# A change to a kernel

A Trainium2 kernel in raw Bass. Each change is traced through the code before it is run; then its result is given, and at the end why.

## The inputs

The reference program's inputs, by name, type and shape:

~~~text
x: float32 [16, 256, 128]
ctx_1024: float32 [16, 64, 128]
mask_BxSxS2_bf1: bool [16, 256, 64]
mask_BxS2_bf1: bool [16, 64]
L0_xattn_Wq: float32 [128, 128]
L0_xattn_Wkv: float32 [128, 256]
L0_xattn_Wo: float32 [128, 128]
L0_ffn_w_gate: float32 [384, 128]
L0_ffn_w_up: float32 [384, 128]
L0_ffn_w_down: float32 [128, 384]
L1_xattn_Wq: float32 [128, 128]
L1_xattn_bq: float32 [128]
L1_xattn_Wk: float32 [128, 128]
L1_xattn_bk: float32 [128]
L1_xattn_Wv: float32 [128, 128]
L1_xattn_bv: float32 [128]
L1_xattn_Wo: float32 [128, 128]
L1_xattn_bo: float32 [128]
L1_ffn_expert_sel: float32 [16, 128]
L1_ffn_keys: float32 [16, 128, 32]
L1_ffn_values: float32 [16, 32, 128]
L1_ffn_route_scale: float32 [1]
L2_xattn_Wq: float32 [128, 128]
L2_xattn_bq: float32 [128]
L2_xattn_Wkv: float32 [128, 256]
L2_xattn_bkv: float32 [256]
L2_xattn_Wo: float32 [128, 128]
L2_xattn_bo: float32 [128]
L2_ffn_Wg: float32 [128, 512]
L2_ffn_bg: float32 [512]
L2_ffn_Wu: float32 [128, 512]
L2_ffn_bu: float32 [512]
L2_ffn_Wd: float32 [512, 128]
L2_ffn_bd: float32 [128]
L2_ffn_Wq: float32 [128, 512]
L2_ffn_keys: float32 [4, 64, 2, 64]
L2_ffn_down_embed: float32 [512, 128]
L2_ffn_up_embed: float32 [512, 128]
L3_xattn_wq_w: float32 [128, 128]
L3_xattn_wk_w: float32 [128, 128]
L3_xattn_wv_w: float32 [128, 128]
L3_xattn_dense_w: float32 [128, 128]
L3_xattn_wq_b: float32 [128]
L3_xattn_wk_b: float32 [128]
L3_xattn_wv_b: float32 [128]
L3_xattn_dense_b: float32 [128]
L3_ffn_gate_w: float32 [8, 128]
L3_ffn_gate_bias: float32 [8]
L3_ffn_w1: float32 [8, 128, 128]
L3_ffn_w3: float32 [8, 128, 128]
L3_ffn_w2: float32 [8, 128, 128]
L3_ffn_sw1: float32 [256, 128]
L3_ffn_sw3: float32 [256, 128]
L3_ffn_sw2: float32 [128, 256]
~~~

## The kernel

This version passes the check below. Parts that the changes do not touch are left out, as marked.

~~~python
from contextlib import ExitStack
import concourse.bass as bass
import numpy as np
from concourse import mybir
F32 = mybir.dt.float32
BF16 = mybir.dt.bfloat16
U8 = mybir.dt.uint8
I16 = mybir.dt.int16
U16 = mybir.dt.uint16
ALU = mybir.AluOpType
ACT = mybir.ActivationFunctionType
AX = mybir.AxisListType
ds = bass.ds
P = 128
B, SQ, SK, D = 16, 256, 64, 128
N_TILES = B * SQ // P
N_GROUPS = N_TILES // 4
GT = 4
GN = GT * P
# ... lines 20 to 28 left out
MOE1_E, MOE1_H, MOE1_K = 16, 32, 4
# ... lines 30 to 32 left out
E3 = 8
TOPK3 = 2
# ... lines 35 to 53 left out
def build(nc, dram):
    with ExitStack() as ctx:
# ... lines 56 to 58 left out
        def S(name):
            if name not in sems:
                sems[name] = ctx.enter_context(nc.semaphore(name))
            return sems[name]
        X = sb("X", [P, N_TILES, D])
        stats = sb("stats", [P, N_TILES, 6])
        W = {}
        pack_sb = {}
        big = sb("big", [P, 2 * N_GROUPS * NC0 * GN])
        HALF = N_GROUPS * NC0 * GN
# ... lines 69 to 88 left out
        gbias3 = sb("gbias3", [P, E3])
        rscale = sb("rscale", [P, 1])
        lnw = sb("lnw", [P, 10, N_TILES])
        hrow = sb("hrow", [P, 2, GN])
        hT = sb("hT", [P, 2, GN])
        qs = sb("qs", [P, 32])
        UP = big[:, 0:HALF].rearrange("p (g n) -> p g n", g=N_GROUPS)
        GATE = big[:, HALF:2 * HALF].rearrange("p (g n) -> p g n", g=N_GROUPS)
        class Carve:
            def __init__(self, limit=2 * HALF):
                self.at, self.limit = 0, limit
# ... lines 100 to 106 left out
        def bank(i):
            return psum[:, i, :]
        def tile_of(A, t):
            return A[:, ds(t, 1), :].rearrange("p a b -> p (a b)")
        def per_group(eng, body, first=0):
            with eng.Fori(0, N_GROUPS // 2 - 1) as k:
                for j in range(2):
                    body(2 * k + j, j, False)
            for g in (N_GROUPS - 2, N_GROUPS - 1):
                body(g, g % 2, g == N_GROUPS - 1)
        def groups2(eng, body):
            with eng.Fori(0, N_GROUPS // 2 - 1) as k:
                for j in range(2):
                    body(2 * k + j, j, True, True)
            body(N_GROUPS - 2, 0, True, False)
            body(N_GROUPS - 1, 1, False, False)
# ... lines 123 to 134 stand in the diff
        def at(s, name):
            return sum(count(x, name) for x in SUB[:SUB.index(s)])
        def settle(eng):
            eng.sem_inc(S("settled"), 1)
# ... lines 139 to 142 left out
                eng.wait_ge(chain, counter[0])
            return step
# ... lines 145 to 155 stand in the diff
            dve.tensor_tensor(diff, me, mo, ALU.subtract).then_inc(ln, 1)
            dve.scalar_tensor_tensor(out=var, in0=ve, scalar=D * LN_EPS, in1=vo, op0=ALU.add, op1=ALU.add).then_inc(ln, 1)
            dve.tensor_tensor(mn, me, mo, ALU.add).then_inc(ln, 1)
            dve.wait_ge(ln, n + 1)
            dve.scalar_tensor_tensor(out=sq, in0=diff, scalar=0.25, in1=diff, op0=ALU.mult, op1=ALU.mult).then_inc(ln, 1)
            dve.wait_ge(ln, n + 3)
            dve.tensor_scalar(mn, mn, 0.5, None, ALU.mult).then_inc(ln, 1)
# ... lines 163 to 168 stand in the diff
            dve.scalar_tensor_tensor(out=e, in0=e, scalar=-0.5, in1=var, op0=ALU.mult, op1=ALU.mult).then_inc(ln, 1)
            dve.wait_ge(ln, n + 7)
            dve.scalar_tensor_tensor(out=rs, in0=e, scalar=1.5, in1=y, op0=ALU.add, op1=ALU.mult).then_inc(ln, 1)
# ... lines 172 to 185 stand in the diff
                ins = dve.tensor_scalar(hrow[:, j, t * P:(t + 1) * P], tile_of(X, 4 * g + t),
                                        mean[:, ds(4 * g + t, 1)], rstd[:, ds(4 * g + t, 1)],
                                        ALU.subtract, ALU.mult)
            ins.then_inc(sem(s, "normed"), 1)
        def turn(pe, s, g, j, bank_free=None):
            pe.wait_ge(sem(s, "normed"), at(s, "normed") + g + 1)
            if bank_free is not None:
                pe.wait_ge(*bank_free)
            for t in range(GT):
                ins = pe.transpose(bank(0)[:, t * P:(t + 1) * P], hrow[:, j, t * P:(t + 1) * P], ident)
            ins.then_inc(sem(s, "turned"), 1)
        def take_turned(act, s, g, j):
            act.wait_ge(sem(s, "turned"), at(s, "turned") + g + 1 + 2)
            act.activation(hT[:, j, :], bank(0), ACT.Copy).then_inc(sem(s, "hT"), 1)
        def residual(dve, s, g, src, last_sub, ready):
            dve.wait_ge(*ready)
            if s in HAS_ROW:
                dve.wait_ge(sem(s, "biased"), at(s, "biased") + g + 1)
            xg = X[:, ds(4 * g, 4), :]
            dve.tensor_tensor(xg, xg, src.rearrange("p (t n) -> p t n", t=GT), ALU.add).then_inc(sem(s, "res"), 1)
            tail_stats(dve, s, g, last_sub)
        def tail_stats(dve, s, g, last_sub):
            if not last_sub:
                dve.wait_ge(sem(s, "res"), at(s, "res") + g + 1 + 1)
                for t in range(GT):
                    dve.bn_stats(tile_of(stats, 4 * g + t), tile_of(X, 4 * g + t)).then_inc(sem(s, "bn"), 1)
# ... lines 212 to 219 stand in the diff
            pool.wait_ge(S("rows"), 1)
            with pool.Fori(0, N_GROUPS) as g:
                pool.wait_ge(sem(s, "normed"), at(s, "normed") + g + 1)
                xg = X[:, ds(4 * g, 4), :]
                pool.tensor_tensor(xg, xg, row.unsqueeze(1).to_broadcast([P, GT, P]), ALU.add)\
                    .then_inc(sem(s, "biased"), 1)
# ... lines 226 to 245 left out
        class Heads:
            def __init__(self, s, scale, rope, keys):
                self.s, self.scale, self.rope, self.keys = s, scale, rope, keys
                self.ahead = 4 if rope else 3
                a = Carve()
                self.kbd = a.take(B * 256).rearrange("p (b n) -> p b n", b=B)
                self.kbd16 = a.take(B * 512, BF16).rearrange("p (b u n) -> p b u n", b=B, u=2)
                self.V2 = a.take(B * P).rearrange("p (b n) -> p b n", b=B)
                self.vw = [a.take(256) for _ in range(2)]
                self.pt = [a.take(2048) for _ in range(2)]
                self.qT = [a.take(256) for _ in range(self.ahead)]
                self.q16 = [a.take(256, BF16) for _ in range(2)]
                self.nm = [a.take(256) for _ in range(2)]
                self.nmT = [a.take(256, BF16) for _ in range(2)]
                self.oT = [a.take(256) for _ in range(2)]
                self.rz = a.take(256)
                if rope:
                    self.kT, self.t1, self.t2 = a.take(B * SK), a.take(512), a.take(512)
                    self.qe, self.qse = [a.take(256) for _ in range(2)], [a.take(256) for _ in range(2)]
                if keys:
                    self.km16, self.kmT = a.take(B * SK, BF16), a.take(B)
        heads = {
# ... lines 268 to 271 left out
        def query_taken(L, n):
            return (S("att_qe"), n) if L.rope else (hs("q16"), hat(L.s, "q16") + n)
        def heads_pool(pool, L):
            s = L.s
            pool.wait_ge(S("rows"), 1)
            pool.wait_ge(sem(s, "go"), at(s, "go") + 1)
# ... lines 278 to 281 left out
                pool.wait_ge(sem(s, "normed"), at(s, "normed") + g + 1)
                xg = X[:, ds(4 * g, 4), :]
                pool.tensor_tensor(xg, xg, row.unsqueeze(1).to_broadcast([P, GT, P]), ALU.add)\
                    .then_inc(sem(s, "biased"), 1)
# ... lines 286 to 317 left out
            else:
                for g in range(N_GROUPS):
# ... lines 320 to 326 stand in the diff
            pe.wait_ge(sem(s, "go"), at(s, "go") + 1)
            def K(i):
# ... lines 329 to 344 left out
                pe.wait_ge(sem(s, "hT"), at(s, "hT") + b // 2 + 1)
# ... lines 346 to 416 left out
                    pe.wait_ge(sem(s, "res"), at(s, "res") + b // 2 + 1)
# ... lines 418 to 445 left out
            for b in range(B + 2):
# ... lines 447 to 454 left out
                if b + L.ahead < B:
                    Q(b + L.ahead)
                if b + 2 < B:
# ... lines 458 to 467 stand in the diff
                act.activation(L.V2[:, 4 * i:4 * i + 4, :].rearrange("p b n -> p (b n)"), bank(5), ACT.Copy)\
                    .then_inc(hs("v"), 1)
            def keys16(i):
                act.wait_ge(hs("k"), hat(s, "k") + 4 * i + 4)
                act.activation(L.kbd16[:, 8 * i:8 * i + 8, 1, :], L.kbd[:, 8 * i:8 * i + 8, :], ACT.Copy,
                               scale=W["umask"][:, 1:2]).then_inc(hs("ka"), 1)
# ... lines 474 to 500 left out
            def exp(b, half):
# ... lines 502 to 504 left out
                act.activation(L.pt[b % 2][:, 1024 * half:1024 * half + 1024],
                               psum[:, 1 + 2 * half:3 + 2 * half, :].rearrange("p c n -> p (c n)"), ACT.Exp,
                               bias=L.kmT[:, b:b + 1] if L.keys else 0.0, scale=L.scale).then_inc(hs("pt"), 1)
            def norm_half(b):
# ... lines 509 to 512 left out
                    act.wait_ge(sem(s, "turned"), at(s, "turned") + g + 1)
                for t in (2, 3) if hf else (0, 1):
                    ins = act.activation(hrow[:, g % 2, t * P:(t + 1) * P], tile_of(X, 4 * g + t), ACT.Identity,
                                         scale=rstd[:, ds(4 * g + t, 1)], bias=shifted[:, ds(4 * g + t, 1)])
                if hf:
                    ins.then_inc(sem(s, "normed"), 1)
# ... lines 519 to 546 left out
            for b in range(B):
# ... lines 548 to 552 left out
                if b + L.ahead < B:
                    takeQ(b + L.ahead)
                if L.rope and b + 3 < B:
                    rotated16(b + 3)
# ... lines 557 to 564 stand in the diff
            def keys(i):
# ... lines 566 to 599 left out
            def res(g):
                residual(dve, s, g, bank(7), False, (hs("o_ps"), hat(s, "o_ps") + 2 * g + 2))
            normalise(dve, s, 0, 0)
            if L.keys:
                dve.wait_ge(S("ld_kmask"), 32)
                dve.tensor_scalar(L.km16, kmrow_u8[:, :], 1.0, MASKED, ALU.subtract, ALU.mult).then_inc(hs("mask"), 1)
                dve.tensor_scalar(L.kmT, kmT_u8[:, :], 1.0, MASKED, ALU.subtract, ALU.mult).then_inc(hs("mask"), 1)
# ... lines 607 to 613 left out
            for b in range(B + 2):
                if b + 2 < B:
                    mx(b + 2, 0)
                    mx(b + 2, 1)
                if b == 0:
# ... lines 619 to 628 stand in the diff
        vw0 = a0m.take(B * 130).rearrange("p (b h n) -> p b h n", b=B, h=2)
        m16 = a0m.take(N_TILES * P, BF16).rearrange("p (t n) -> p t n", t=N_TILES)
# ... lines 631 to 641 left out
            pe.sem_inc(sem(s, "turned"), 2)
# ... lines 643 to 653 left out
                turn(pe, s, g, g % 2, (sem(s, "hT"), at(s, "hT") + g) if g else None)
            def Q(g):
                pe.wait_ge(sem(s, "hT"), at(s, "hT") + g + 1)
# ... lines 657 to 707 left out
                    pe.wait_ge(sem(s, "res"), at(s, "res") + g + 1)
# ... lines 709 to 741 left out
        def att0_act(act):
            s = "a0"
            def keys(i):
                act.wait_ge(hs("k_ps"), i + 1)
                for h in range(2):
                    act.activation(kbd[:, 8 * i:8 * i + 8, h * SK:(h + 1) * SK],
                                   bank(3 + i).rearrange("p (b k) -> p b k", k=SK), ACT.Copy,
                                   scale=W["kmask64"][:, h:h + 1]).then_inc(hs("k"), 1)
# ... lines 750 to 796 left out
            dve.sem_inc(sem(s, "res"), 1)
# ... lines 798 to 820 left out
                    .then_inc(sem(s, "res"), 1)
# ... lines 822 to 835 left out
            dve.sem_inc(sem(s, "stats"), 1)
# ... lines 837 to 850 left out
            dve.sem_inc(sem(nxt, "go"), 1)
# ... lines 852 to 871 left out
                    pool.wait_ge(sem(s, "ln"), 2 * LN_STEPS)
                pool.wait_ge(sem(s, "turned"), at(s, "turned") + g + 1)
# ... lines 874 to 877 left out
                ins.then_inc(sem(s, "normed"), 1)
# ... lines 879 to 942 left out
        def f0_dve(dve):
# ... lines 944 to 950 left out
            bc = lambda a: a.unsqueeze(1).to_broadcast([P, 2, N_TILES])
# ... lines 952 to 966 left out
                dve.wait_ge(sem(s, "turned"), at(s, "turned") + g + 1)
                dve.tensor_copy(hrow[:, g % 2, :], xq[g % 2]).then_inc(sem(s, "normed"), 1)
# ... lines 969 to 1097 left out
        def f0_pe(pe):
# ... lines 1099 to 1101 left out
                    turn(pe, "f0", g + 1, 1 - g % 2, (sem("f0", "hT"), at("f0", "hT") + g + 1))
                pe.wait_ge(sem("f0", "hT"), at("f0", "hT") + g + 1)
# ... lines 1104 to 1112 left out
            for g in range(N_GROUPS):
                pe.wait_ge(S("f0_oq"), g + 1)
                if g >= 2:
                    pe.wait_ge(sem("f0", "res"), at("f0", "res") + g)
                for t in range(GT):
                    for c in range(NC0):
                        ins = pe.matmul(bank(7 - g % 2)[:, t * P:(t + 1) * P],
                                        prod_f[g % 2][:, c * GN + t * P:c * GN + (t + 1) * P],
# ... lines 1121 to 1144 stand in the diff
                def keys(t):
                    pe.wait_ge(S("f1_hid"), 4 * g + t + 1)
                    pe.matmul(bank(2 + t % 2), hT[:, j, t * P:(t + 1) * P], W["f1_keys"], start=True, stop=True)\
# ... lines 1148 to 1157 left out
                        pe.wait_ge(sem("f1", "res"), at("f1", "res") + g + 1)
# ... lines 1159 to 1174 left out
                tr(3)
                val(2)
# ... lines 1177 to 1190 stand in the diff
                for t in range(GT):
                    act.wait_ge(S("f1_tr"), 4 * g + t + 1)
                    if t >= 2:
# ... lines 1194 to 1228 stand in the diff
                if t >= 2:
                    dve.wait_ge(S("f1_tr"), 4 * g + t - 1)
# ... lines 1231 to 1234 left out
            def res(g):
                residual(dve, s, g, bank(7), False, (S("f1_val"), 4 * g + 4))
            def body(g, j):
                fixed = isinstance(g, int)
                hidden(g, 0)
                hidden(g, 1)
                if not (fixed and g == 0):
                    res(g - 1)
# ... lines 1243 to 1249 stand in the diff
            with dve.Fori(0, 2) as k:
                body(2 * k + 1, 1)
                body(2 * k + 2, 0)
            for g in range(5, N_GROUPS):
                body(g, g % 2)
# ... lines 1255 to 1260 stand in the diff
        ew_all = f2.take(GT * NH2 * 512)
        ew = [ew_all[:, t * NH2 * 512:(t + 1) * NH2 * 512] for t in range(GT)]
        ew_v = ew_all.rearrange("p (t n) -> p t n", t=GT)
        aT = f2.take(4 * 512).rearrange("p (c n) -> p c n", c=4)
# ... lines 1265 to 1283 left out
        def f2_pe(pe):
# ... lines 1285 to 1290 left out
                pe.wait_ge(sem(s, "hT"), at(s, "hT") + G + 1)
# ... lines 1292 to 1303 left out
                    pe.wait_ge(sem(s, "res"), at(s, "res") + g + 1)
# ... lines 1305 to 1309 left out
            def body(g, j, one_more, two_more):
# ... lines 1311 to 1354 left out
        def f2_act(act):
# ... lines 1356 to 1376 left out
            def exps(G, t):
# ... lines 1378 to 1380 left out
                for h in range(NH2):
                    if not (isinstance(G, int) and G == 0 and 4 * t + h < 2):
                        act.wait_ge(S("f2_mw"), 16 * G + 4 * t + h - 1)
                    act.activation(bank(EX_BANK + h % 2), ssum[t][:, h * 512:(h + 1) * 512], ACT.Exp,
                                   bias=shift2[:, t * NH2 + h:t * NH2 + h + 1]).then_inc(S("f2_ew"), 1)
            def norm(g, j):
                act.wait_ge(sem(s, "turned"), at(s, "turned") + g + 1)
                for t in range(GT):
                    ins = act.activation(hrow[:, j, t * P:(t + 1) * P], tile_of(X, 4 * g + t), ACT.Identity,
                                         scale=rstd[:, ds(4 * g + t, 1)], bias=shifted[:, ds(4 * g + t, 1)])
                ins.then_inc(sem(s, "normed"), 1)
# ... lines 1392 to 1400 left out
            def body(g, j, one_more, two_more):
                act.wait_ge(S("f2_pwT"), 4 * g + 1)
                for c in range(4):
                    act.wait_ge(S("f2_g_ps"), 4 * g + c + 1)
                    if c:
                        act.wait_ge(S("f2_aT"), 4 * g + c)
                    act.activation(sl[c % 2], bank(3), ACT.Silu, bias=col("f2_bg%d" % c)).then_inc(S("f2_sl"), 1)
                    act.wait_ge(S("f2_e_ps"), 4 * g + c + 1)
                    act.activation(sgT[:, c, :], bank(5), ACT.Silu).then_inc(S("f2_sg"), 1)
                    if c == 1 and two_more:
                        norm(g + 2, j)
                if one_more:
                    act.preload_act_table_set("natural_log_exp_and_others")
                if two_more:
                    take_turned(act, s, g + 2, j)
                if one_more:
                    logs(g + 1)
                    logz(g + 1)
                for t in range(GT):
                    if one_more:
                        exps(g + 1, t)
                    if two_more:
                        sims(g + 2, t, g + 1)
            groups2(act, body)
        def f2_pool(pool):
# ... lines 1426 to 1443 left out
            def bias(g):
                pool.wait_ge(sem(s, "normed"), at(s, "normed") + g + 1)
                xg = X[:, ds(4 * g, 4), :]
                pool.tensor_tensor(xg, xg, row.unsqueeze(1).to_broadcast([P, GT, P]), ALU.add)\
                    .then_inc(sem(s, "biased"), 1)
# ... lines 1449 to 1465 left out
        def f2_dve(dve):
# ... lines 1467 to 1529 left out
            def body(g, j, one_more, two_more):
                if one_more:
                    top(g + 1, 0)
                for c in range(4):
                    n = 4 * g + c
                    dve.wait_ge(S("f2_sl"), n + 1 + 1)
                    dve.wait_ge(S("f2_u_ps"), n + 1)
                    dve.scalar_tensor_tensor(out=aT[:, c, :], in0=bank(4 + 2 * (c % 2)),
                                             scalar=col("f2_bu%d" % c), in1=sl[c % 2],
                                             op0=ALU.add, op1=ALU.mult).then_inc(S("f2_aT"), 1)
                    if one_more:
                        best(g + 1, c)
                        if c < 3:
                            top(g + 1, c + 1)
                    if c == 1:
                        total(g)
                if one_more:
                    less_best(g + 1)
                    z(g + 1)
                    shift(g + 1)
                for t in range(GT):
                    dve.wait_ge(S("f2_tr"), 4 * g + t + 1)
                    dve.wait_ge(S("f2_sg"), 4 * g + 4 + 1)
                    if t >= 2:
                        dve.wait_ge(S("f2_o_ps"), 4 * g + t - 1)
                    dve.tensor_tensor(pwT[t % 2].rearrange("p (c n) -> p c n", c=4),
                                      bank(6 - 2 * (t % 2)).rearrange("p (c n) -> p c n", c=4),
                                      sgT[:, :, t * P:(t + 1) * P], ALU.mult).then_inc(S("f2_pwT"), 1)
                    if one_more:
                        weigh(g + 1, t)
                residual(dve, s, g, bank(7), False, (S("f2_o_ps"), 4 * g + 4))
            groups2(dve, body)
# ... lines 1562 to 1567 stand in the diff
        s3 = f3.take(GT * 4).rearrange("p (i t) -> p i t", i=4)
# ... lines 1569 to 1586 stand in the diff
                    pe.wait_ge(S("f3_sil"), n + 1)
                    pe.matmul(bank(1 + e % 2), W["f3_w1"][:, e * P:(e + 1) * P], hT[:, j, :], start=True, stop=True)\
                        .then_inc(S("f3_1_ps"), 1)
                    pe.wait_ge(S("f3_hid"), n + 1)
                    pe.matmul(bank(3 + e % 2), W["f3_w3"][:, e * P:(e + 1) * P], hT[:, j, :], start=True, stop=True)\
                        .then_inc(S("f3_3_ps"), 1)
# ... lines 1593 to 1598 stand in the diff
                    for t in range(GT):
# ... lines 1600 to 1607 left out
                for e in range(1, CH3):
                    up(e)
                    down(e - 1)
                    if e == 4 and not last:
                        turn(pe, s, g + 1, 1 - j, (sem("f3", "hT"), at("f3", "hT") + g + 1))
# ... lines 1613 to 1627 stand in the diff
                    act.wait_ge(S("f3_1_ps"), n + 1)
                    act.wait_ge(S("f3_hid"), n + 1)
                    act.activation(sil3[e % 2], bank(1 + e % 2), ACT.Silu).then_inc(S("f3_sil"), 1)
# ... lines 1631 to 1673 stand in the diff
                    dve.wait_ge(S("f3_sil"), n + 1 + 2)
# ... lines 1675 to 1678 left out
                def add(e):
                    n = CH3 * g + e
                    dve.wait_ge(S("f3_y_ps"), n + 1)
                    for t in range(GT):
                        xt = tile_of(X, 4 * g + t)
                        if e:
                            dve.wait_ge(S("f3_x"), 4 * (E3 * g + e - 1) + t + 1)
                        dve.scalar_tensor_tensor(out=xt, in0=bank(5 + e % 2)[:, t * P:(t + 1) * P],
                                                 scalar=gate3[:, t * E3 + e:t * E3 + e + 1], in1=xt,
                                                 op0=ALU.mult, op1=ALU.add).then_inc(S("f3_x"), 1)
                    dve.wait_ge(S("f3_x"), 4 * (E3 * g + e) + 4)
                    dve.sem_inc(S("f3_y"), 1)
                hid(0)
                for e in range(1, CH3):
                    hid(e)
# ... lines 1694 to 1700 stand in the diff
                xg = X[:, ds(4 * g, 4), :]
                dve.tensor_tensor(xg, xg, bank(5).rearrange("p (t n) -> p t n", t=GT), ALU.add)\
                    .then_inc(S("f3_y"), 1)
                dve.wait_ge(S("f3_y"), 9 * g + 9 + 2)
                dve.sem_inc(sem("f3", "res"), 1)
            groups2(dve, body)
        def setup_dve(dve):
            dve.wait_ge(S("ld_const"), 16)
            dve.memset(qs[:, 14:32], 0.0).then_inc(S("cst"), 1)
            dve.memset(qs[:, 13:14], ROUND).then_inc(S("cst"), 1)
# ... lines 1711 to 1715 left out
            dve.sem_inc(sem("a0", "stats"), 1)
# ... lines 1717 to 1722 left out
        def rows_finish_dve(dve):
# ... lines 1724 to 1731 left out
            dve.sem_inc(S("rows"), 1)
            dve.sem_inc(S("f2_simw"), 1)
        def rows_pe(pe):
# ... lines 1735 to 1740 left out
            for c in range(8):
# ... lines 1742 to 1747 stand in the diff
            x_in = dram["x"].rearrange("(t p) d -> p t d", p=P)
            sp.dma_start(X[:, 0:LN0, :], x_in[:, 0:LN0, :]).then_inc(S("ld_x"), 16)
            sp.dma_start(pack_sb["const"][:, :], dram["pack_const"]).then_inc(S("ld_const"), 16)
            sp.dma_start(pack_sb["a0"][:, :], dram["pack_a0"]).then_inc(S("ld_a0"), 16)
            sp.dma_start(ctx_sb[:, :, :].rearrange("p b k -> p (b k)"), dram["ctx"]).then_inc(S("ld_ctx"), 16)
            sp.dma_start(mask_u8[:, :], dram["mask"]).then_inc(S("ld_mask"), 16)
            sp.dma_start(X[:, LN0:N_TILES, :], x_in[:, LN0:N_TILES, :]).then_inc(S("ld_x"), 16)
            sp.dma_start(kmrow_u8[:, :], dram["kmrow"].to_broadcast([P, B * SK])).then_inc(S("ld_kmask"), 16)
            sp.dma_start(kmT_u8[:, :], dram["kmT"]).then_inc(S("ld_kmask"), 16)
            sp.dma_start(pack_sb["f0"][:, :], dram["pack_f0"]).then_inc(S("ld_f0"), 16)
            sp.dma_start(rows_bc[:, :], dram["rows"].to_broadcast([P, 4 * P])).then_inc(S("ld_rows"), 16)
            sp.dma_start(gbias3[:, :], dram["gbias"].to_broadcast([P, E3])).then_inc(S("ld_rows"), 16)
# ... lines 1760 to 1765 left out
            with sp.Fori(0, N_GROUPS) as g:
                sp.wait_ge(sem("f3", "res"), at("f3", "res") + g + 1 + 1)
                sp.dma_start(dram["out"].rearrange("(g t p) d -> p g t d", p=P, t=GT)[:, ds(g, 1)]
                             .rearrange("p a t d -> p (a t) d"), X[:, ds(4 * g, 4), :]).then_inc(S("stored"), 16)
            sp.wait_ge(S("stored"), 16 * N_GROUPS)
        @block.vector
        def _(dve):
            setup_dve(dve)
            for s, nxt in (("a0", "f0"), ("a1", "f1"), ("a2", "f2"), ("a3", "f3")):
                if s == "a0":
                    ln_finish_dve(dve, s)
# ... lines 1777 to 1784 stand in the diff
            act.wait_ge(S("cst"), 3)
            for s, nxt in (("a0", "f0"), ("a1", "f1"), ("a2", "f2"), ("a3", "f3")):
                if s == "a0":
                    ln_finish_act(act, s)
# ... lines 1789 to 1796 stand in the diff
            pe.wait_ge(S("cst"), 3)
            for s, nxt in (("a0", "f0"), ("a1", "f1"), ("a2", "f2"), ("a3", "f3")):
                if s == "a0":
                    att0_pe(pe)
# ... lines 1801 to 1807 stand in the diff
            pool.wait_ge(S("ld_const"), 16)
# ... lines 1809 to 1826 left out
    for n, L in (("q", SQ), ("k", SK)):
# ... lines 1828 to 1903 left out
~~~

## The check

Each version is built for the chip and then run in the instruction-level simulator with its race detector on. The run must end, and the outputs must be finite and agree with the reference within bounds. A version can fail by a data race, a semaphore race, a deadlock, NaN or inf, wrong values, a read of memory that it has not written, or a refusal by the build. The simulator fills memory that was never written with NaN and refuses most reads of bytes that still belong to an earlier tile.

## Change 1, to the kernel above

~~~diff
--- before.py
+++ after.py
@@ -123,12 +123,19 @@
         SUB = ("a0", "f0", "a1", "f1", "a2", "f2", "a3", "f3")
         HAS_ROW = {"a1": 0, "a2": 1, "a3": 2, "f2": 3}
         LN0 = 12
+        EARLY = 24
+        LN_PARTS = {"a0": ((0, LN0), (LN0, N_TILES)), "f1": ((0, EARLY), (EARLY, N_TILES)),
+                    "f3": ((0, EARLY), (EARLY, N_TILES))}
         LN_STEPS = 10
         ALL = dict(stats=1, ln=LN_STEPS, var=1, std=1, normed=N_GROUPS, turned=N_GROUPS, hT=N_GROUPS, biased=N_GROUPS,
                    res=N_GROUPS, bn=N_TILES, go=1)
+        def ln_parts(s):
+            return LN_PARTS.get(s, ((0, N_TILES),))
         def count(s, name):
+            if name in ("stats", "ln", "var", "std"):
+                return ALL[name] * len(ln_parts(s))
             if s == "a0":
-                return ALL[name] * (2 if name in ("stats", "ln", "var", "std") else 0 if name in ("biased", "go") else 1)
+                return 0 if name in ("biased", "go") else ALL[name]
             return 0 if (name == "biased" and s not in HAS_ROW) or (name == "go" and s[0] == "f") else ALL[name]
         def sem(s, name):
             return S(s + "_go" if name == "go" and s[0] == "f" else "all_" + name)
@@ -145,11 +152,11 @@
         mean, rstd, shifted, rlevel = lnw[:, 0, :], lnw[:, 1, :], lnw[:, 8, :], lnw[:, 9, :]
         ext_all = sb("ext", [P, 4, N_TILES])
         ext, normext = ext_all[:, 0:2, :], ext_all[:, 2:4, :]
-        def ln_finish_dve(dve, s, k=0):
-            lo, hi = ((0, LN0), (LN0, N_TILES))[k] if s == "a0" else (0, N_TILES)
+        def ln_var_dve(dve, s, k=0):
+            lo, hi = ln_parts(s)[k]
             me, mo, ve, vo = (stats[:, lo:hi, i] for i in (1, 4, 2, 5))
-            diff, sq, var, y, e = (lnw[:, i, lo:hi] for i in (2, 3, 4, 6, 7))
-            mn, rs, sh = (a[:, lo:hi] for a in (mean, rstd, shifted))
+            diff, sq, var = (lnw[:, i, lo:hi] for i in (2, 3, 4))
+            mn = mean[:, lo:hi]
             n = at(s, "ln") + k * LN_STEPS
             ln = sem(s, "ln")
             dve.wait_ge(sem(s, "stats"), at(s, "stats") + k + 1)
@@ -163,6 +170,12 @@
             dve.wait_ge(ln, n + 4)
             dve.scalar_tensor_tensor(out=var, in0=var, scalar=1.0 / D, in1=sq, op0=ALU.mult, op1=ALU.add)\
                 .then_inc(sem(s, "var"), 1)
+        def ln_rstd_dve(dve, s, k=0):
+            lo, hi = ln_parts(s)[k]
+            var, y, e = (lnw[:, i, lo:hi] for i in (4, 6, 7))
+            mn, rs, sh = (a[:, lo:hi] for a in (mean, rstd, shifted))
+            n = at(s, "ln") + k * LN_STEPS
+            ln = sem(s, "ln")
             dve.wait_ge(sem(s, "std"), at(s, "std") + k + 1)
             dve.tensor_tensor(e, y, y, ALU.mult).then_inc(ln, 1)
             dve.wait_ge(ln, n + 6)
@@ -172,14 +185,23 @@
             dve.wait_ge(ln, n + 8)
             dve.scalar_tensor_tensor(out=sh, in0=mn, scalar=-1.0, in1=rs, op0=ALU.mult, op1=ALU.mult).then_inc(ln, 2)
             dve.wait_ge(ln, n + LN_STEPS)
+        def ln_finish_dve(dve, s, k=0):
+            ln_var_dve(dve, s, k)
+            ln_rstd_dve(dve, s, k)
         def ln_finish_act(act, s, k=0):
-            lo, hi = ((0, LN0), (LN0, N_TILES))[k] if s == "a0" else (0, N_TILES)
+            lo, hi = ln_parts(s)[k]
             if s[0] == "a" and k == 0:
                 act.preload_act_table_set("natural_log_exp_and_others")
             act.wait_ge(sem(s, "var"), at(s, "var") + k + 1)
             act.activation(lnw[:, 5, lo:hi], lnw[:, 4, lo:hi], ACT.Ln).then_inc(S("all_lnv"), 1)
-            act.wait_ge(S("all_lnv"), SUB.index(s) + k + (s != "a0") + 1)
+            act.wait_ge(S("all_lnv"), at(s, "var") + k + 1)
             act.activation(lnw[:, 6, lo:hi], lnw[:, 5, lo:hi], ACT.Exp, scale=-0.5).then_inc(sem(s, "std"), 1)
+        def normalise_act(act, s, g, j):
+            act.wait_ge(sem(s, "turned"), at(s, "turned") + g + 1)
+            for t in range(GT):
+                ins = act.activation(hrow[:, j, t * P:(t + 1) * P], tile_of(X, 4 * g + t), ACT.Identity,
+                                     scale=rstd[:, ds(4 * g + t, 1)], bias=shifted[:, ds(4 * g + t, 1)])
+            ins.then_inc(sem(s, "normed"), 1)
         def normalise(dve, s, g, j):
             dve.wait_ge(sem(s, "turned"), at(s, "turned") + g + 1)
             for t in range(GT):
@@ -212,8 +234,8 @@
                 for i, op in enumerate((ALU.max, ALU.min) if s == "a0" else ()):
                     dve.tensor_reduce(ext[:, i, ds(4 * g, GT)], X[:, ds(4 * g, GT), :], AX.X, op)\
                         .then_inc(S("f0_ext"), 1)
-        def stats_done(dve, s, nxt):
-            dve.wait_ge(sem(s, "bn"), at(s, "bn") + N_TILES)
+        def stats_done(dve, s, nxt, k=0):
+            dve.wait_ge(sem(s, "bn"), at(s, "bn") + ln_parts(nxt)[k][1])
             dve.sem_inc(sem(nxt, "stats"), 1)
         def bias_rows(pool, s):
             row = addrow[:, HAS_ROW[s], :]
@@ -320,7 +342,10 @@
                     weights(2 * g)
                     weights(2 * g + 1)
                     rows(g)
-        def heads_pe(pe, L):
+        class Ahead:
+            def __init__(self, s):
+                self.s, self.early = s, len(ln_parts(s)) == 2
+        def heads_pe(pe, L, nxt):
             s = L.s
             pe.wait_ge(S("ld_" + s), 16)
             pe.wait_ge(S("ld_ctx"), 16)
@@ -458,10 +483,14 @@
                     MX(b + 2, 1)
                 if 1 <= b <= B:
                     PV(b - 1, 1)
+                if b == B and nxt.early:
+                    nxt.logits0(pe)
                 if b >= 2:
                     O(b - 2)
+                if b == B - 1 and nxt.early:
+                    turn(pe, nxt.s, 0, 0, query_taken(L, B))
                 turn_ahead(b)
-        def heads_act(act, L):
+        def heads_act(act, L, nxt):
             s = L.s
             def values(i):
                 act.wait_ge(hs("v_ps"), hat(s, "v_ps") + i + 1)
@@ -557,8 +586,15 @@
                 take_ahead(b)
                 if b == 2:
                     keys16(1)
+                if b == B - 2 and nxt.early:
+                    ln_finish_act(act, nxt.s, 0)
+            if nxt.early:
+                normalise_act(act, nxt.s, 1, 1)
+                take_turned(act, nxt.s, 0, 0)
+                nxt.probs0(act)
         def heads_dve(dve, L, nxt):
             s = L.s
+            early = nxt.early
             v = lambda a: a.rearrange("p (b k) -> p b k", k=SK)
             c = [0]
             step = link(dve, hs("prep"), c)
@@ -619,10 +655,18 @@
                     keys(1)
                 if 1 <= b <= B:
                     norm(b - 1)
+                if b == B - 2 and early:
+                    ln_rstd_dve(dve, nxt.s, 0)
+                    normalise(dve, nxt.s, 0, 0)
+                if b == B and early:
+                    nxt.gates0(dve)
                 if b >= 2 and b % 2:
                     res((b - 3) // 2)
-            stats_done(dve, s, nxt)
-            dve.sem_inc(sem(nxt, "go"), 1)
+                if b == B - 3 and early:
+                    stats_done(dve, s, nxt.s, 0)
+                    ln_var_dve(dve, nxt.s, 0)
+            stats_done(dve, s, nxt.s, int(early))
+            dve.sem_inc(sem(nxt.s, "go"), 1)
         a0m = Carve()
         kbd = a0m.take(B * P).rearrange("p (b n) -> p b n", b=B)
         kbd16 = a0m.take(B * P, BF16).rearrange("p (b n) -> p b n", b=B)
@@ -1121,24 +1165,55 @@
                                         f0w["down"][:, c * P:(c + 1) * P], start=(c == 0), stop=(c == NC0 - 1))
                 ins.then_inc(S("f0_o_ps"), 1)
         f1 = Carve()
+        f1.at = f1.limit - 2280
         prob1 = [f1.take(GT * MOE1_E) for _ in range(2)]
         top1 = f1.take(GT * 8).rearrange("p (t k) -> p t k", t=GT)
         f1s = f1.take(GT * 2).rearrange("p (i t) -> p i t", i=2)
         gate1 = f1.take(GT * MOE1_E)
         hid1 = [f1.take(512) for _ in range(2)]
         hidT1 = [f1.take(512) for _ in range(2)]
+        def f1_logits(pe, g, j):
+            pe.wait_ge(sem("f1", "hT"), at("f1", "hT") + g + 1)
+            if isinstance(g, int) and g == 0:
+                pe.wait_ge(S("ld_f1"), 16)
+            else:
+                pe.wait_ge(S("f1_ex"), g)
+            for t in range(GT):
+                ins = pe.matmul(bank(1)[:, t * MOE1_E:(t + 1) * MOE1_E], hT[:, j, t * P:(t + 1) * P],
+                                W["f1_sel"], start=True, stop=True)
+            ins.then_inc(S("f1_lg"), 1)
+        def f1_exps(act, g, j):
+            act.wait_ge(S("f1_lg"), g + 1)
+            act.activation(prob1[j], bank(1)[:, 0:GT * MOE1_E], ACT.Exp, scale=-1.0).then_inc(S("f1_ex"), 1)
+        def f1_gates(dve, g, j):
+            pr = prob1[j].rearrange("p (t e) -> p t e", t=GT)
+            ga = gate1.rearrange("p (t e) -> p t e", t=GT)
+            dve.wait_ge(S("f1_ex"), g + 1)
+            dve.tensor_scalar(prob1[j], prob1[j], 1.0, None, ALU.add).then_inc(S("f1_g"), 1)
+            dve.wait_ge(S("f1_g"), 8 * g + 1)
+            dve.reciprocal(prob1[j], prob1[j]).then_inc(S("f1_g"), 1)
+            dve.wait_ge(S("f1_g"), 8 * g + 2)
+            settle(dve)
+            for t in range(GT):
+                dve.max(top1[:, t, :], pr[:, t, :]).then_inc(S("f1_top"), 1)
+            dve.wait_ge(S("f1_top"), 4 * g + 4)
+            dve.tensor_reduce(f1s[:, 0, :], top1[:, :, 0:MOE1_K], AX.X, ALU.add).then_inc(S("f1_g"), 1)
+            dve.tensor_tensor(ga, pr, top1[:, :, MOE1_K - 1:MOE1_K].to_broadcast([P, GT, MOE1_E]), ALU.is_ge)\
+                .then_inc(S("f1_g"), 1)
+            dve.wait_ge(S("f1_g"), 8 * g + 3)
+            dve.tensor_scalar(f1s[:, 0, :], f1s[:, 0, :], 1e-9, None, ALU.max).then_inc(S("f1_g"), 1)
+            dve.wait_ge(S("f1_g"), 8 * g + 5)
+            dve.reciprocal(f1s[:, 1, :], f1s[:, 0, :]).then_inc(S("f1_g"), 1)
+            dve.tensor_tensor(ga, ga, pr, ALU.mult).then_inc(S("f1_g"), 1)
+            dve.wait_ge(S("f1_g"), 8 * g + 7)
+            dve.scalar_tensor_tensor(out=ga, in0=ga, scalar=rscale[:, 0:1],
+                                     in1=f1s[:, 1, :].unsqueeze(2).to_broadcast([P, GT, MOE1_E]),
+                                     op0=ALU.mult, op1=ALU.mult).then_inc(S("f1_g"), 1)
+            dve.wait_ge(S("f1_g"), 8 * g + 8)
         def f1_pe(pe):
             s = "f1"
-            pe.wait_ge(S("ld_f1"), 16)
-            turn(pe, s, 0, 0)
             def logits(g, j):
-                pe.wait_ge(sem("f1", "hT"), at("f1", "hT") + g + 1)
-                pe.wait_ge(S("f1_prob"), g + 1)
-                for t in range(GT):
-                    ins = pe.matmul(bank(1)[:, t * MOE1_E:(t + 1) * MOE1_E], hT[:, j, t * P:(t + 1) * P],
-                                    W["f1_sel"], start=True, stop=True)
-                ins.then_inc(S("f1_lg"), 1)
-            logits(0, 0)
+                f1_logits(pe, g, j)
             def body(g, j, last):
                 if not last:
                     turn(pe, s, g + 1, 1 - j, (sem("f1", "hT"), at("f1", "hT") + g + 1))
@@ -1177,14 +1252,7 @@
                 val(3)
             per_group(pe, body)
         def f1_act(act):
-            act.sem_inc(S("f1_prob"), 1)
             act.sem_inc(S("f1_hidT"), 2)
-            act.activation(qs[:, 30:31], qs[:, 31:32], ACT.Sigmoid)
-            take_turned(act, "f1", 0, 0)
-            def probs(g, j):
-                act.wait_ge(S("f1_lg"), g + 1)
-                act.activation(prob1[j], bank(1)[:, 0:GT * MOE1_E], ACT.Sigmoid).then_inc(S("f1_prob"), 1)
-            probs(0, 0)
             def body(g, j, last):
                 if not last:
                     take_turned(act, "f1", g + 1, 1 - j)
@@ -1194,35 +1262,16 @@
                         act.wait_ge(S("f1_val"), 4 * g + t - 1)
                     act.activation(hidT1[t % 2], bank(4 + t % 2), ACT.Copy).then_inc(S("f1_hidT"), 1)
                     if t == 1 and not last:
-                        probs(g + 1, 1 - j)
-            per_group(act, body)
+                        f1_exps(act, g + 1, 1 - j)
+            body(0, 0, False)
+            ln_finish_act(act, "f1", 1)
+            with act.Fori(0, 3) as k:
+                body(2 * k + 1, 1, False)
+                body(2 * k + 2, 0, False)
+            body(N_GROUPS - 1, 1, True)
         def f1_dve(dve):
             s = "f1"
             dve.sem_inc(S("f1_hid"), 2)
-            normalise(dve, s, 0, 0)
-            normalise(dve, s, 1, 1)
-            def gates(g, j):
-                pr = prob1[j].rearrange("p (t e) -> p t e", t=GT)
-                ga = gate1.rearrange("p (t e) -> p t e", t=GT)
-                dve.wait_ge(S("f1_prob"), g + 1 + 1)
-                settle(dve)
-                for t in range(GT):
-                    dve.max(top1[:, t, :], pr[:, t, :]).then_inc(S("f1_top"), 1)
-                dve.wait_ge(S("f1_top"), 4 * g + 4)
-                dve.tensor_reduce(f1s[:, 0, :], top1[:, :, 0:MOE1_K], AX.X, ALU.add).then_inc(S("f1_g"), 1)
-                dve.tensor_tensor(ga, pr, top1[:, :, MOE1_K - 1:MOE1_K].to_broadcast([P, GT, MOE1_E]), ALU.is_ge)\
-                    .then_inc(S("f1_g"), 1)
-                dve.wait_ge(S("f1_g"), 6 * g + 1)
-                dve.tensor_scalar(f1s[:, 0, :], f1s[:, 0, :], 1e-9, None, ALU.max).then_inc(S("f1_g"), 1)
-                dve.wait_ge(S("f1_g"), 6 * g + 3)
-                dve.reciprocal(f1s[:, 1, :], f1s[:, 0, :]).then_inc(S("f1_g"), 1)
-                dve.tensor_tensor(ga, ga, pr, ALU.mult).then_inc(S("f1_g"), 1)
-                dve.wait_ge(S("f1_g"), 6 * g + 5)
-                dve.scalar_tensor_tensor(out=ga, in0=ga, scalar=rscale[:, 0:1],
-                                         in1=f1s[:, 1, :].unsqueeze(2).to_broadcast([P, GT, MOE1_E]),
-                                         op0=ALU.mult, op1=ALU.mult).then_inc(S("f1_g"), 1)
-                dve.wait_ge(S("f1_g"), 6 * g + 6)
-            gates(0, 0)
             ga = gate1.rearrange("p (t e) -> p t e", t=GT)
             def hidden(g, t):
                 dve.wait_ge(S("f1_h_ps"), 4 * g + t + 1)
@@ -1243,7 +1292,9 @@
                 hidden(g, 2)
                 hidden(g, 3)
                 if not (fixed and g == N_GROUPS - 1):
-                    gates(g + 1, 1 - j)
+                    f1_gates(dve, g + 1, 1 - j)
+                if fixed and g == 0:
+                    ln_finish_dve(dve, s, 1)
                 if not (fixed and g >= N_GROUPS - 2):
                     normalise(dve, s, g + 2, j)
             body(0, 0)
@@ -1255,6 +1306,10 @@
             res(N_GROUPS - 1)
             stats_done(dve, s, "a2")
             dve.sem_inc(sem("a2", "go"), 1)
+        ahead_f1 = Ahead("f1")
+        ahead_f1.logits0 = lambda pe: f1_logits(pe, 0, 0)
+        ahead_f1.probs0 = lambda act: f1_exps(act, 0, 0)
+        ahead_f1.gates0 = lambda dve: f1_gates(dve, 0, 0)
         f2 = Carve()
         sim = f2.take(GT * 512)
         ssum = [f2.take(NH2 * 512) for _ in range(GT)]
@@ -1562,6 +1617,7 @@
             stats_done(dve, s, "a3")
             dve.sem_inc(sem("a3", "go"), 1)
         f3 = Carve()
+        f3.at = f3.limit - 2304
         p3 = [f3.take(GT * E3) for _ in range(2)]
         w3b = f3.take(GT * E3)
         top3 = f3.take(GT * 8).rearrange("p (t k) -> p t k", t=GT)
@@ -1569,18 +1625,58 @@
         gate3 = f3.take(GT * E3)
         sil3 = [f3.take(512) for _ in range(2)]
         hid3 = [f3.take(512) for _ in range(2)]
+        def f3_bank(g):
+            return bank(5 if isinstance(g, int) and g == 0 else 7)
+        def f3_logits(pe, g, j):
+            pe.wait_ge(sem("f3", "hT"), at("f3", "hT") + g + 1)
+            if isinstance(g, int) and g == 0:
+                pe.wait_ge(S("ld_f3"), 16)
+            else:
+                pe.wait_ge(S("f3_p"), g)
+            for t in range(GT):
+                ins = pe.matmul(f3_bank(g)[:, t * E3:(t + 1) * E3], hT[:, j, t * P:(t + 1) * P], W["f3_gate"],
+                                start=True, stop=True)
+            ins.then_inc(S("f3_lg"), 1)
+        def f3_exps(act, g, j):
+            act.wait_ge(S("f3_mx"), g + 1)
+            act.activation(p3[j], p3[j], ACT.Exp).then_inc(S("f3_ex"), 1)
+        v3 = lambda a: a.rearrange("p (t e) -> p t e", t=GT)
+        def f3_gates(dve, g, j):
+            bc = lambda a: a.unsqueeze(2).to_broadcast([P, GT, E3])
+            if isinstance(g, int) and g == 0:
+                dve.wait_ge(S("ld_rows"), 48)
+            dve.wait_ge(S("f3_lg"), g + 1)
+            dve.tensor_reduce(s3[:, 0, :], v3(f3_bank(g)[:, 0:GT * E3]), AX.X, ALU.max).then_inc(S("f3_g"), 1)
+            dve.wait_ge(S("f3_g"), 9 * g + 1)
+            dve.tensor_tensor(v3(p3[j]), v3(f3_bank(g)[:, 0:GT * E3]), bc(s3[:, 0, :]), ALU.subtract)\
+                .then_inc(S("f3_mx"), 1)
+            dve.wait_ge(S("f3_ex"), g + 1)
+            dve.tensor_reduce(s3[:, 1, :], v3(p3[j]), AX.X, ALU.add).then_inc(S("f3_g"), 1)
+            dve.wait_ge(S("f3_g"), 9 * g + 2)
+            dve.reciprocal(s3[:, 2, :], s3[:, 1, :]).then_inc(S("f3_g"), 1)
+            dve.wait_ge(S("f3_g"), 9 * g + 3)
+            dve.tensor_tensor(v3(p3[j]), v3(p3[j]), bc(s3[:, 2, :]), ALU.mult).then_inc(S("f3_p"), 1)
+            dve.wait_ge(S("f3_p"), g + 1)
+            dve.tensor_tensor(v3(w3b), v3(p3[j]), gbias3[:, :].unsqueeze(1).to_broadcast([P, GT, E3]), ALU.add)\
+                .then_inc(S("f3_g"), 1)
+            dve.wait_ge(S("f3_g"), 9 * g + 4)
+            settle(dve)
+            for t in range(GT):
+                dve.max(top3[:, t, :], w3b[:, t * E3:(t + 1) * E3]).then_inc(S("f3_g"), 1)
+            dve.wait_ge(S("f3_g"), 9 * g + 8)
+            dve.tensor_tensor(v3(gate3), v3(w3b), top3[:, :, TOPK3 - 1:TOPK3].to_broadcast([P, GT, E3]), ALU.is_ge)\
+                .then_inc(S("f3_g"), 1)
+            dve.wait_ge(S("f3_g"), 9 * g + 9)
+            dve.tensor_tensor(gate3, gate3, p3[j], ALU.mult).then_inc(S("f3_gate"), 1)
+            dve.wait_ge(S("f3_gate"), g + 1)
+        ahead_f3 = Ahead("f3")
+        ahead_f3.logits0 = lambda pe: f3_logits(pe, 0, 0)
+        ahead_f3.probs0 = lambda act: f3_exps(act, 0, 0)
+        ahead_f3.gates0 = lambda dve: f3_gates(dve, 0, 0)
         def f3_pe(pe):
             s = "f3"
-            pe.wait_ge(S("ld_f3"), 16)
-            turn(pe, s, 0, 0)
             def logits(g, j):
-                pe.wait_ge(sem("f3", "hT"), at("f3", "hT") + g + 1)
-                pe.wait_ge(S("f3_p"), g + 1)
-                for t in range(GT):
-                    ins = pe.matmul(bank(7)[:, t * E3:(t + 1) * E3], hT[:, j, t * P:(t + 1) * P], W["f3_gate"],
-                                    start=True, stop=True)
-                ins.then_inc(S("f3_lg"), 1)
-            logits(0, 0)
+                f3_logits(pe, g, j)
             def body(g, j, last):
                 def up(e):
                     n = CH3 * g + e
@@ -1593,6 +1689,9 @@
                 def down(e):
                     n = CH3 * g + e
                     pe.wait_ge(S("f3_hid"), n + 1 + 2)
+                    if isinstance(g, int) and g == 0 and e == 0:
+                        pe.wait_ge(S("f3_mx"), 1)
+                        pe.wait_ge(sem(s, "res"), at(s, "res") + 1)
                     if e < CH3 - 1:
                         pe.wait_ge(S("f3_y"), 9 * g + (e + 1 if e else 2))
                     bk = bank(5 + min(e, E3) % 2)
@@ -1613,15 +1712,14 @@
                     if e == CH3 - 2 and not last:
                         logits(g + 1, 1 - j)
                 down(CH3 - 1)
-            per_group(pe, body)
+            body(0, 0, False)
+            with pe.Fori(0, 3) as k:
+                body(2 * k + 1, 1, False)
+                body(2 * k + 2, 0, False)
+            body(N_GROUPS - 1, 1, True)
         def f3_act(act):
-            act.sem_inc(S("f3_p"), 1)
             act.sem_inc(S("f3_sil"), 2)
-            take_turned(act, "f3", 0, 0)
-            def probs(g, j):
-                act.wait_ge(S("f3_mx"), g + 1)
-                act.activation(p3[j], p3[j], ACT.Exp).then_inc(S("f3_ex"), 1)
-            probs(0, 0)
+            ln_finish_act(act, "f3", 1)
             def body(g, j, last):
                 for e in range(CH3):
                     n = CH3 * g + e
@@ -1631,43 +1729,13 @@
                     if e == 4 and not last:
                         take_turned(act, "f3", g + 1, 1 - j)
                 if not last:
-                    probs(g + 1, 1 - j)
+                    f3_exps(act, g + 1, 1 - j)
             per_group(act, body)
         def f3_dve(dve):
             s = "f3"
-            dve.wait_ge(S("ld_rows"), 48)
             for n, v in (("hid", 2), ("y", 2)):
                 dve.sem_inc(S("f3_" + n), v)
-            normalise(dve, s, 0, 0)
-            normalise(dve, s, 1, 1)
-            v3 = lambda a: a.rearrange("p (t e) -> p t e", t=GT)
-            bc = lambda a: a.unsqueeze(2).to_broadcast([P, GT, E3])
-            def gates(g, j):
-                dve.wait_ge(S("f3_lg"), g + 1)
-                dve.tensor_reduce(s3[:, 0, :], v3(bank(7)[:, 0:GT * E3]), AX.X, ALU.max).then_inc(S("f3_g"), 1)
-                dve.wait_ge(S("f3_g"), 9 * g + 1)
-                dve.tensor_tensor(v3(p3[j]), v3(bank(7)[:, 0:GT * E3]), bc(s3[:, 0, :]), ALU.subtract)\
-                    .then_inc(S("f3_mx"), 1)
-                dve.wait_ge(S("f3_ex"), g + 1)
-                dve.tensor_reduce(s3[:, 1, :], v3(p3[j]), AX.X, ALU.add).then_inc(S("f3_g"), 1)
-                dve.wait_ge(S("f3_g"), 9 * g + 2)
-                dve.reciprocal(s3[:, 2, :], s3[:, 1, :]).then_inc(S("f3_g"), 1)
-                dve.wait_ge(S("f3_g"), 9 * g + 3)
-                dve.tensor_tensor(v3(p3[j]), v3(p3[j]), bc(s3[:, 2, :]), ALU.mult).then_inc(S("f3_p"), 1)
-                dve.wait_ge(S("f3_p"), g + 1 + 1)
-                dve.tensor_tensor(v3(w3b), v3(p3[j]), gbias3[:, :].unsqueeze(1).to_broadcast([P, GT, E3]), ALU.add)\
-                    .then_inc(S("f3_g"), 1)
-                dve.wait_ge(S("f3_g"), 9 * g + 4)
-                settle(dve)
-                for t in range(GT):
-                    dve.max(top3[:, t, :], w3b[:, t * E3:(t + 1) * E3]).then_inc(S("f3_g"), 1)
-                dve.wait_ge(S("f3_g"), 9 * g + 8)
-                dve.tensor_tensor(v3(gate3), v3(w3b), top3[:, :, TOPK3 - 1:TOPK3].to_broadcast([P, GT, E3]), ALU.is_ge)\
-                    .then_inc(S("f3_g"), 1)
-                dve.wait_ge(S("f3_g"), 9 * g + 9)
-                dve.tensor_tensor(gate3, gate3, p3[j], ALU.mult).then_inc(S("f3_gate"), 1)
-                dve.wait_ge(S("f3_gate"), g + 1)
-            gates(0, 0)
+            ln_finish_dve(dve, s, 1)
             def body(g, j, one_more, two_more):
                 def hid(e):
                     n = CH3 * g + e
@@ -1694,7 +1762,7 @@
                     if e - 1 < E3:
                         add(e - 1)
                 if one_more:
-                    gates(g + 1, 1 - j)
+                    f3_gates(dve, g + 1, 1 - j)
                 if two_more:
                     normalise(dve, s, g + 2, j)
                 dve.wait_ge(S("f3_y_ps"), CH3 * g + CH3)
@@ -1742,6 +1810,7 @@
                 ins = pe.matmul(bank(6)[:, c * NK2:(c + 1) * NK2], W["f2_wqT"][0:64, c * P:(c + 1) * P],
                                 W["f2_keysT"][0:64, c * NK2:(c + 1) * NK2], start=True, stop=True)
             ins.then_inc(S("bvwo"), 1)
+        ahead = {"f1": ahead_f1, "f2": Ahead("f2"), "f3": ahead_f3}
         block = ctx.enter_context(nc.Block())
         @block.sync
         def _(sp):
@@ -1777,8 +1846,9 @@
                     att0_dve(dve, nxt)
                 else:
                     ln_finish_dve(dve, s)
-                    heads_dve(dve, heads[s], nxt)
-                ln_finish_dve(dve, nxt)
+                    heads_dve(dve, heads[s], ahead[nxt])
+                if nxt in ("f0", "f2"):
+                    ln_finish_dve(dve, nxt)
                 {"f0": f0_dve, "f1": f1_dve, "f2": f2_dve, "f3": f3_dve}[nxt](dve)
         @block.scalar
         def _(act):
@@ -1789,8 +1859,9 @@
                     att0_act(act)
                 else:
                     ln_finish_act(act, s)
-                    heads_act(act, heads[s])
-                ln_finish_act(act, nxt)
+                    heads_act(act, heads[s], ahead[nxt])
+                if nxt in ("f0", "f2"):
+                    ln_finish_act(act, nxt)
                 {"f0": f0_act, "f1": f1_act, "f2": f2_act, "f3": f3_act}[nxt](act)
         @block.tensor
         def _(pe):
@@ -1801,7 +1872,7 @@
                     pe.wait_ge(S("f0_wr"), 3)
                     rows_pe(pe)
                 else:
-                    heads_pe(pe, heads[s])
+                    heads_pe(pe, heads[s], ahead[nxt])
                 {"f0": f0_pe, "f1": f1_pe, "f2": f2_pe, "f3": f3_pe}[nxt](pe)
         @block.gpsimd
         def _(pool):
~~~

### Trace

1. Hunks in order.
- `LN_PARTS`, `count`: stats, ln, var and std count twice for a0, f1 and f3.
- `ln_var_dve` and `ln_rstd_dve` split the old LN finish; `normalise_act` is new (hrow, rstd, shifted, "normed").
- `stats_done` takes k.
- `heads_pe`, `heads_act` and `heads_dve` start f1/f3 group 0 and ACT-normalised group 1 inside a1/a3 (banks 0, 1, 5; hrow, hT).
- f1 and f3 carves move to the end of `big`; gates move out; f1's sigmoid becomes exp, add, reciprocal.
- f3 bank 5 for g = 0; new waits in `down`; loops split 1 + 3x2 + 1.
- Block bodies call `ln_finish_*` only for f0 and f2.

2. Carves. f1: prob1 2x64=128, top1 32, f1s 8, gate1 64, hid1 1024, hidT1 1024, total 2280, equal to `f1.at = f1.limit - 2280`. f3: 64+32+32+16+32+1024+1024 = 2224, under 2304. Heads take about 21,300 words at most (bf16 counted as half words); NC0 is not printed, so overlap with the tail of `big` cannot be formed exactly. No fault shown.

3. Counts. `wait_ge(S("all_lnv"), at(s, "var") + k + 1)`: var and lnv both advance once per part, a0 two, f0 one, a1 one, so f1 part 0 waits for 5, part 1 for 6. That agrees. f1_g increments are add 1, reciprocal 2, reduce 3, is_ge 4, max 5, reciprocal 6, mult 7, last 8; waits 8g+1, +2, +3, +5, +7, +8 match.

4. Are 24 tiles of statistics ready at `b == B - 3`? At b = 13, `res((b - 3) // 2)` is res(5), executed above `stats_done(dve, s, nxt.s, 0)`, so tiles 0..23 have bn_stats; the wait is at+24. The second `stats_done` after the loop waits at+32. Both close by `ln_parts(nxt)[k][1]`.

5. Can part 0 overwrite rstd that a1 still reads? `ln_rstd_dve` waits std, which ACT raises at its b = 14, after a1's `norm_half` reads in the same FIFO; the Trainium skill's PSUM page states that the ScalarE queue is strict FIFO. a1's ACT normalisation is needed by queries run four or three batches ahead, so it lies before b = 14. Groups 6 and 7 are outside 0:24 in any case. The old mean is read only by DVE. Safe on the printed lines.

6. Group 0 of f1. DVE at b = 14: `ln_rstd_dve(dve, nxt.s, 0)` ends with `dve.wait_ge(ln, n + LN_STEPS)`, then `normalise(dve, nxt.s, 0, 0)` waits turned >= at+1. The semaphore carries an extra 2 from `pe.sem_inc(sem(s, "turned"), 2)`. at("f1","turned") = 24, so 25 means 23 real turns: a1's group 6 has left hrow[:,0]. Right. PE at b = 15 turns it after normed >= at+1.

7. Group 1 of f1, on ACT after the b loop: `normalise_act(act, nxt.s, 1, 1)`. It waits only `turned >= 24 + 1 + 1 = 26`, that is 24 real turns, all of a1's and none of f1's. The last of those is a1's group 7, turned some batches before the end. It then reads `rstd[:, ds(4, 1)]` to `ds(7, 1)` and `shifted` likewise, for tiles 4..7. Who writes these? DVE's `rs` and `sh` for columns 0:24 in `ln_rstd_dve` at its b = 14. Is there an ACT wait on "ln" after those writes? None in `normalise_act`. `ln_finish_act(act, nxt.s, 0)` waits on var, which precedes the rstd writes: DVE writes rs only after std, which ACT itself raises. So ACT raises std, DVE starts, and ACT goes on into b = 15.

8. Does something at ACT's b = 15 order it indirectly? The exps of batch 15 depend on the scores from PE and on row maxima: `mx(b + 2, ...)` for 15 ran at DVE's b = 13. `pt[b % 2]` becomes free through PV(13), at PE's b = 14. If PE waits for DVE's norm(13) before PV(14), that norm is at DVE's b = 14, above `ln_rstd_dve` in the body. DVE's next product, norm(14), is at b = 15 and feeds O(14), at PE's b = 16; ACT's loop ends at 15. PE's own wait on f1's normed is `turn(pe, nxt.s, 0, 0, ...)`, last in its b = 15 apart from `turn_ahead`, after the PV(14) work. exp(15) must precede PV(15) at b = 16, but needs nothing from that turn. Lines 502-504 and 548-552 are left out and cannot be checked; no printed line gives the edge.

9. `take_turned(act, nxt.s, 0, 0)` would give it: it waits turned >= 27, a real turn of f1's group 0, which follows normed and hence ln. But it stands after `normalise_act`. By contrast `f2_act`'s `norm(g + 2)` waits for turned of f2 group g, so that same shape of wait already implies f2's LN is done. With g = 1 that implication vanishes. So four ACT reads of rstd and shifted are unordered with DVE writes.

10. A second effect: DVE increments "all_normed" for group 0 and ACT for group 1, with no order between them. PE's `turn` of group 0 waits at+1, which ACT's increment alone could satisfy. PE could then transpose hrow[:,0] unwritten. This semaphore race needs ACT's increment, which comes after the reads of step 7. The same two faults stand in a3 for f3.

11. Remaining places. Bank 1 for `f1_logits(pe, 0, 0)`: it waits hT of f1 group 0, raised by ACT after all exps out of banks 1-4, closed by FIFO order. Bank 5 for f3's group 0: PV's banks are not printed, so left open. Bank 0: `query_taken(L, B)` waits for the last query's reader. hT[:,0] was last read by Q for a1's group 6, before that.

12. Waiting cycles? ACT b = 14 waits var, from DVE b = 13, which needs o_ps 12 from PE's O(11) at b = 13, with exp(12) long issued. DVE b = 16 `gates0` waits f1_ex, from logits0 at PE b = 16 after take_turned; PE needs exp(15), normed and DVE's norm(14), which is at b = 15. In f1, DVE waits std of part 1 after `f1_gates(1)`; what ACT's body(0) needs from DVE is issued above that. No cycle shows.

13. f3's `down(0)` for g = 0 writes bank 5 only after f3_mx >= 1, following the gate reads of that bank in DVE order, with res >= at+1. ACT's exp of the logits is covered by f3_ex. These hold.

14. Weighing. Step 7 holds on every schedule as a missing order: nothing printed orders ACT's reads of rstd/shifted after DVE's writes, although the real timing may often give right values. Step 10's semaphore race is met later, at the increment following those reads. The forecast is a data race on lnw, with the semaphore race second, and an unseen wait in the left-out lines as the chance of a pass.

Verdict before the run: it fails with a data race (chance of passing: 22 in 100).

### Result

The version failed with a data race.

~~~text
RaceCondition: Single-core race (core 0)
WRITE(lnw) without proper synchronization with prior op READ(lnw) which is Activation instruction #245, but this WRITE is only synchronized with Activation instructions through #242.
Prior Instruction I-4707 : ACT Activation wait:S[all_turned]>=26 out=[dt.float32@hrow_set+512:[[1024, 128], [1, 128]]] in=[dt.float32@X_set+512:[[4096, 128], [1, 128]], dt.float32@lnw_set+260:[[320, 128], [1, 1]], dt.float32@lnw_set+36:[[320, 128], [1, 1]], 0] func=ActivationFunctionType.Identity 
Current Instruction I-964 : DVE TensorScalarPtr wait:S[all_ln]>=47 out=[dt.float32@lnw_set+32:[[320, 128], [1, 24]]] in=[dt.float32@lnw_set+224:[[320, 128], [1, 24]], 1.5, dt.float32@lnw_set+192:[[320, 128], [1, 24]]] op0=AluOpType.add reverse0=False op1=AluOpType.mult reverse1=False apply_transpose=False is_tensor_scalar_addr=False is_scalar_tensor_tensor=True is_tensor_tensor_scan=False negate_second_output=False  update:S[all_ln]++1
~~~

## Trying a fix

Step 7 found this: I-4707, ACT's `normalise_act` read after `all_turned` >= 26, is unordered with I-964, DVE's rstd write after `all_ln` >= 47. Waiting for group 0's "normed" orders it after the DVE writes and also closes step 10's increment race, for f1 and f3.

~~~diff
--- before.py
+++ after.py
@@ -198,4 +198,5 @@
             act.activation(lnw[:, 6, lo:hi], lnw[:, 5, lo:hi], ACT.Exp, scale=-0.5).then_inc(sem(s, "std"), 1)
         def normalise_act(act, s, g, j):
+            act.wait_ge(sem(s, "normed"), at(s, "normed") + g)
             act.wait_ge(sem(s, "turned"), at(s, "turned") + g + 1)
             for t in range(GT):
~~~

With g = 1 the wait is for at+1, raised by DVE's `normalise` of group 0, which follows its wait for all LN steps. ACT's reads and its own increment then come after it. ACT already raised std at b = 14, so no cycle shows. PE waits for at+2 before DVE can normalise group 2. The remaining risk is a fault hidden until now: the carves at the end of `big`, or f3's bank 5, which rest on left-out lines. Chance of passing: 77 in 100.

The patched version passed the check.

The patched version passed, so the pair in the message is ordered in the simulator; it was not run on a chip. The one wait cures both the data race and step 10's race, in f1 and f3, though no run tested the second alone. It gives up ACT normalising group 1 while DVE still normalises group 0. No further place to mend shows. The pass raises no objection on the carves or bank 5.

## Why change 1 failed

The rule comes from the code and the message: a reader on another engine needs a wait that can be satisfied only after the writes, whether by the writer's own signal or by a later one that is ordered after it, as "normed" of group 0 is here. A count made of earlier turns does not supply it. Before the change DVE normalised group 1 of f1 and f3 itself, after its own wait for all LN steps, so neither the reads nor the increments of "normed" crossed engines there.

A chip could be harmed: the Trainium skill's architecture page says engines run in parallel and synchronize only through semaphores. Group 1 could be normalised with a1's old rstd (not run).

The trace in hindsight. Steps 7 to 9 decided it, and they hold. Step 1's last line is too short, since the block bodies also still call `ln_finish_*` for a0 to a3.

Step 8 rested partly on left-out lines; the result settles that they give no edge. Step 7's "some batches before the end" and step 5's timing of `norm_half` rest on unseen lines too. The carve overlap of step 2 and the bank 5 doubt of step 11 raise no objection in the patched version. Step 10's second fault is absent there: ACT waits `at(s, "normed") + g`, 25 in f1, before its increment. DVE's group 2 increment follows PE's turn of group 1, because `f1_gates` and `f3_gates` of group 1 come before it.

To carry over. When a step moves to another engine or an earlier place, recount what its remaining waits imply for its first group: a turn count that implies finished statistics for later groups may, for an early group, cover only the previous sublayer. Where two engines increment one counter, check also that each increment which a wait does not count is ordered after that wait, or after the increments that the wait counts.
